# Sharing the first-layer ReLU of the last batch block between the Scalar and Vector engines

A Trainium2 kernel in raw Bass, reviewed for correctness before it was run.

## The reference

~~~python
import numpy as np
import jax
import jax.numpy as jnp
def _softmax(x, axis=-1):
    return jax.nn.softmax(x, axis=axis)
def _gelu(x):
    return jax.nn.gelu(x, approximate=True)
def _silu(x):
    return jax.nn.silu(x)
def _sigmoid(x):
    return jax.nn.sigmoid(x)
def _layernorm(x, axis=-1, eps=1e-05):
    m = jnp.mean(x, axis=axis, keepdims=True)
    v = jnp.var(x, axis=axis, keepdims=True)
    return (x - m) / jnp.sqrt(v + eps)
def _scatter_add(tgt, idx, src, axis=0):
    return tgt.at[idx].add(src)
def _segment_sum(src, seg, n):
    return jax.ops.segment_sum(src, seg, n)
kernel_name = 'mk_rec_standalone_d1_rec_r8_199663'
def setup_inputs(seed: int=0):
    np.random.seed(seed)
    _w = jnp.asarray
    def _rec_inputs():
        import jax
        import jax.numpy as jnp
        _rk = jax.random.key(seed)
        r_input_data = jax.random.uniform(jax.random.fold_in(_rk, 1), (1024, 12500), jnp.float32, 0.0, 1)
        return r_input_data
    r_input_data = _rec_inputs()
    def _L0_rec_setup():
        import jax, jax.numpy as jnp
        import numpy as np
        B, N_DIMS, EMBED_DIM = (1024, 12500, 16)
        H1, H2 = (128, 64)
        def _xavier(key, shape):
            fan_in, fan_out = (shape[-1], shape[-2] if len(shape) > 1 else shape[-1])
            lim = jnp.sqrt(6.0 / (fan_in + fan_out)).astype(jnp.float32)
            return jax.random.uniform(key, shape, jnp.float32, -lim, lim)
        key = jax.random.key(seed)
        ks = jax.random.split(key, 9)
        input_data = jax.random.uniform(ks[0], (B, N_DIMS), jnp.float32)
        W_lin = _xavier(ks[1], (1, N_DIMS))
        b_lin = jnp.zeros((1,), jnp.float32)
        factors = _xavier(ks[2], (N_DIMS, EMBED_DIM))
        W1 = _xavier(ks[3], (H1, EMBED_DIM))
        b1 = jnp.zeros((H1,), jnp.float32)
        W2 = _xavier(ks[4], (H2, H1))
        b2 = jnp.zeros((H2,), jnp.float32)
        W3 = _xavier(ks[5], (1, H2))
        b3 = jnp.zeros((1,), jnp.float32)
        return {'input_data': input_data, 'W_lin': W_lin, 'b_lin': b_lin, 'factors': factors, 'W1': W1, 'b1': b1, 'W2': W2, 'b2': b2, 'W3': W3, 'b3': b3}
    _L0_rec_all = _L0_rec_setup()
    _L0_rec_in = {k: v for k, v in _L0_rec_all.items() if k in ('W_lin', 'b_lin', 'factors', 'W1', 'b1', 'W2', 'b2', 'W3', 'b3')}
    del _L0_rec_all
    return {'r_input_data': r_input_data, 'L0_rec_W_lin': _L0_rec_in['W_lin'], 'L0_rec_b_lin': _L0_rec_in['b_lin'], 'L0_rec_factors': _L0_rec_in['factors'], 'L0_rec_W1': _L0_rec_in['W1'], 'L0_rec_b1': _L0_rec_in['b1'], 'L0_rec_W2': _L0_rec_in['W2'], 'L0_rec_b2': _L0_rec_in['b2'], 'L0_rec_W3': _L0_rec_in['W3'], 'L0_rec_b3': _L0_rec_in['b3']}
def reference(r_input_data, L0_rec_W_lin, L0_rec_b_lin, L0_rec_factors, L0_rec_W1, L0_rec_b1, L0_rec_W2, L0_rec_b2, L0_rec_W3, L0_rec_b3):
    import jax
    import jax.numpy as jnp
    def _L0_rec_ref(input_data, W_lin, b_lin, factors, W1, b1, W2, b2, W3, b3):
        import jax, jax.numpy as jnp
        import numpy as np
        B, N_DIMS, EMBED_DIM = (1024, 12500, 16)
        H1, H2 = (128, 64)
        def _xavier(key, shape):
            fan_in, fan_out = (shape[-1], shape[-2] if len(shape) > 1 else shape[-1])
            lim = jnp.sqrt(6.0 / (fan_in + fan_out)).astype(jnp.float32)
            return jax.random.uniform(key, shape, jnp.float32, -lim, lim)
        x_reg = input_data @ W_lin.T + b_lin
        emb = input_data @ factors
        sum_squared = jnp.square(emb.sum(axis=1))
        squared_sum = (jnp.square(input_data) @ jnp.square(factors)).sum(axis=1)
        h = jax.nn.relu(emb @ W1.T + b1)
        h = jax.nn.relu(h @ W2.T + b2)
        dnn_out = h @ W3.T + b3
        x = x_reg + 0.5 * (sum_squared - squared_sum)[:, None] + dnn_out
        x = 0.5 + jax.nn.sigmoid(x) * 5.0
        return x.squeeze()
    y = _L0_rec_ref(r_input_data, L0_rec_W_lin, L0_rec_b_lin, L0_rec_factors, L0_rec_W1, L0_rec_b1, L0_rec_W2, L0_rec_b2, L0_rec_W3, L0_rec_b3)
    return y
_drawn_inputs = setup_inputs
def setup_inputs(seed=0):
    import zlib
    import numpy as np
    out = dict(_drawn_inputs(seed))
    spreads = {'L0_rec_b1': (0.0, 2.0), 'L0_rec_b2': (0.0, 2.0)}
    factors = {'L0_rec_W2': 4.11,
     'r_input_data': 2.809,
     'L0_rec_W_lin': 8.0,
     'L0_rec_factors': 3.77,
     'L0_rec_W1': 4.883}
    for name, (base, spread) in spreads.items():
        noise = np.random.default_rng([zlib.crc32(name.encode()), seed]).standard_normal(out[name].shape)
        drawn = base * np.exp(spread * noise) if base else spread * noise
        out[name] = jnp.asarray(drawn.astype(out[name].dtype))
    for name, factor in factors.items():
        out[name] = (out[name] * factor).astype(out[name].dtype)
    return out
~~~

## The kernel before

This version passed the check below.

~~~python
from contextlib import ExitStack
import concourse.bass as bass
from concourse import mybir
ALU = mybir.AluOpType
ACT = mybir.ActivationFunctionType
AX = mybir.AxisListType
F32 = mybir.dt.float32
BF16 = mybir.dt.bfloat16
B, N, EMB = 1024, 12500, 16
H1, H2 = 128, 64
P = 128
LIN = EMB + 1
WZ = LIN + 1
REST = N % P
HALF = B // 2
CHUNKS = 8
RING = 4
ENDS = 32
ALL = (N - REST) // P
GROUPS = (ALL - 1) // CHUNKS
END_GROUPS = ENDS // CHUNKS
TOTAL = 2 * GROUPS - END_GROUPS
ROUNDS = (GROUPS // RING, (GROUPS - END_GROUPS) // RING)
W_END = ALL - ENDS
assert GROUPS % RING == 0 and (ALL - 1) % CHUNKS == 0 and END_GROUPS == RING
REST_K = 32
REST_SETS = -(-REST // REST_K)
REST_COLS = B // (P // REST_K)
BY_DVE = 3
BY_ACT = (3, 2)
PITCH = CHUNKS * HALF + 64
BLOCKS = ((0, 512), (512, 352), (864, 160))
LAST = len(BLOCKS) - 1
PIECES = ((1, 0, (4, 2), (4, 2)), (1, 12, (4, 1), (4, 1)), (1, 22, (3,), (3,)), (1, 28, (2,), (2,)),
          (2, 0, (2, 2), (2, 2)), (2, 8, (2, 2), (2, 2)), (2, 16, (2, 2), (2, 2)), (2, 24, (2, 1), (2, 1)),
          (2, 30, (1,), (1,)))
CLEAR = 256
C_W1 = 0
C_W2 = C_W1 + H1
C_B1 = C_W2 + H2
C_B2 = C_B1 + 1
C_W3 = C_B2 + 1
C_BLIN = C_W3 + 2
C_B3 = C_BLIN + 1
C_SE = C_B3 + 1
C_SX = C_SE + 1
C_HALF = C_SX + 1
C_ALL = C_HALF + 4
HD_P = ALL * LIN
HD_L = HD_P + C_ALL
HD = HD_L + REST_SETS * LIN
def fm_kernel(nc, head, x_first, x_rest, x_groups, x_end, out):
    with ExitStack() as ctx:
        def sb(name, shape, dt=F32):
            return ctx.enter_context(nc.sbuf_tensor(name, shape, dt))
        def bank(name):
            return ctx.enter_context(nc.psum_tensor(name, [P, HALF], F32))
        def sem(name):
            return ctx.enter_context(nc.semaphore(name))
        hd = sb("hd", [P, HD])
        xf = sb("xf", [P, B])
        xl = sb("xl", [P, REST_SETS, REST_COLS])
        xr = sb("xr", [P, RING, CHUNKS, HALF])
        sqf = sb("sqf", [P, B])
        sql = sb("sql", [P, REST_SETS, REST_COLS])
        sq = sb("sq", [P, RING, CHUNKS, HALF])
        fsq = sb("fsq", [P, ALL, EMB])
        fsql = sb("fsql", [P, REST_SETS, EMB])
        s_all = sb("s_all", [P, ALL])
        wr = sb("wr", [P, RING, CHUNKS, LIN])
        wz = sb("wz", [P, RING, CHUNKS, WZ])
        ws = sb("ws", [P, ENDS + 1 + REST_SETS, WZ])
        bias = sb("bias", [P, 1])
        zero = sb("zero", [P, HALF], BF16)
        lin = sb("lin", [P, B])
        rest = sb("rest", [P, BLOCKS[2][1]])
        qs = sb("qs", [P, BLOCKS[LAST][1]])
        h1 = sb("h1", [P, B])
        h2 = sb("h2", [P, HALF])
        gsq = sb("gsq", [P, B // 4])
        sg = sb("sg", [P, B // 4])
        y = sb("y", [P, B // 4])
        warm = sb("warm", [P, 1])
        w = hd[:, 0:HD_P].rearrange("p (c k) -> p c k", k=LIN)
        pr = hd[:, HD_P:HD_L]
        wl = hd[:, HD_L:HD].rearrange("p (c k) -> p c k", k=LIN)
        p_lin = [bank("p_lin0"), bank("p_lin1")]
        p_sq = bank("p_sq")
        p_tot = [bank("p_tot0"), bank("p_tot1")]
        p_h1 = [bank("p_h10"), bank("p_h11")]
        p_h2 = bank("p_h2")
        hd_landed = sem("hd_landed")
        first_landed = sem("first_landed")
        rest_landed = sem("rest_landed")
        x_landed = [sem(f"x_landed{s}") for s in range(RING)]
        end_landed = [sem(f"end_landed{i}") for i in range(len(PIECES))]
        y_stored = sem("y_stored")
        zero_set = sem("zero_set")
        pads_set = sem("pads_set")
        fsq_ready = sem("fsq_ready")
        s_ready = sem("s_ready")
        bias_ready = sem("bias_ready")
        ws_ready = sem("ws_ready")
        wr_ready = sem("wr_ready")
        wz_ready = sem("wz_ready")
        first_squared = sem("first_squared")
        rest_squared = sem("rest_squared")
        act_squared = sem("act_squared")
        dve_squared = sem("dve_squared")
        sq_used = sem("sq_used")
        act_end_squared = sem("act_end_squared")
        dve_end_squared = sem("dve_end_squared")
        rest_copied = sem("rest_copied")
        squares_done = sem("squares_done")
        qs_ready = sem("qs_ready")
        nb = range(len(BLOCKS))
        p_lin_done = [sem(f"p_lin_done{k}") for k in nb]
        lin_ready = [sem(f"lin_ready{k}") for k in nb]
        p_h1_done = [sem(f"p_h1_done{k}") for k in nb]
        h1a_ready = [sem(f"h1a_ready{k}") for k in nb]
        h1b_ready = [sem(f"h1b_ready{k}") for k in nb]
        p_h2_done = [sem(f"p_h2_done{k}") for k in nb]
        h2_ready = [sem(f"h2_ready{k}") for k in nb]
        p_es_done = [sem(f"p_es_done{k}") for k in nb]
        gsq_ready = [sem(f"gsq_ready{k}") for k in nb]
        p_tot_done = [sem(f"p_tot_done{k}") for k in nb]
        sg_ready = [sem(f"sg_ready{k}") for k in nb]
        y_ready = [sem(f"y_ready{k}") for k in nb]
        block = ctx.enter_context(nc.Block())
        def half(h):
            return slice(h * HALF, (h + 1) * HALF)
        def cols(k):
            c, n = BLOCKS[k]
            return slice(c, c + n)
        def part(k, u):
            c, n = BLOCKS[k]
            return slice(c + u * n // 2, c + (u + 1) * n // 2)
        def row(k):
            c, n = BLOCKS[k]
            return slice(c // 2, (c + n) // 2)
        def quarter(k, q):
            c, n = BLOCKS[k]
            return slice(c + q * n // 4, c + (q + 1) * n // 4)
        def line(k):
            c, n = BLOCKS[k]
            return slice(c // 4, (c + n) // 4)
        def tot_bank(k):
            return p_tot[k % 2]
        def end_bank(k):
            return p_lin[k % 2]
        def width(i):
            return BLOCKS[PIECES[i][0]][1]
        def piece(a, i, c, n):
            at = ENDS * (BLOCKS[PIECES[i][0]][0] - HALF)
            return a[:, at + c * width(i):at + (c + n) * width(i)]
        xe = xr[:, :].rearrange("p s c b -> p (s c b)")
        sq_end = sq[:, :].rearrange("p s c b -> p (s c b)")
        def chunks(i):
            return sum(PIECES[i][2]) + sum(PIECES[i][3])
        def last_slot(i):
            k, c = PIECES[i][:2]
            return (ENDS * (BLOCKS[k][0] - HALF) + (c + chunks(i)) * BLOCKS[k][1] - 1) // (CHUNKS * HALF)
        def act_count(i, j):
            return sum(len(q[2]) for q in PIECES[:i]) + j + 1
        def dve_count(i, j):
            return sum(len(q[3]) for q in PIECES[:i]) + j + 1
        @block.sync
        def _(sp):
            sp.dma_start(hd[:, :], head).then_inc(hd_landed, 16)
            sp.dma_start(xf[:, :], x_first).then_inc(first_landed, 16)
            sp.dma_start(xl[:, :, :].rearrange("p c b -> p (c b)"), x_rest).then_inc(rest_landed, 16)
            for s in range(RING):
                sp.dma_start(xr[:, s].rearrange("p c b -> p (c b)"), x_groups[s, :, 0:CHUNKS * HALF]).then_inc(x_landed[s], 16)
            with sp.Fori(1, sum(ROUNDS)) as r:
                for s in range(RING):
                    sp.wait_ge(sq_used, RING * r + s + 1)
                    sp.dma_start(xr[:, s].rearrange("p c b -> p (c b)"),
                                 x_groups[bass.ds(RING * r + s, 1), :, 0:CHUNKS * HALF].rearrange("g p n -> (g p) n")
                                 ).then_inc(x_landed[s], 16)
            at = 0
            for i in range(len(PIECES)):
                c, n = PIECES[i][1], chunks(i)
                rows = x_end[at:at + P * n * width(i)].rearrange("(p m) -> p m", p=P)
                sp.wait_ge(sq_used, TOTAL + last_slot(i) + 1)
                sp.dma_start(piece(xe, i, c, n), rows).then_inc(end_landed[i], 16)
                at += P * n * width(i)
            for k in range(len(BLOCKS)):
                sp.wait_ge(y_ready[k], 1)
                sp.dma_start(out[cols(k)].rearrange("(q b) -> q b", q=4), y[0:P:32, line(k)]).then_inc(y_stored, 16)
            sp.wait_ge(y_stored, 16 * len(BLOCKS))
        @block.gpsimd
        def _(pool):
            nc.gpsimd.memset(wz[:, :, :, :], 0.0).then_inc(pads_set, 1)
            nc.gpsimd.memset(ws[:, :, :], 0.0).then_inc(pads_set, 1)
            pool.wait_ge(hd_landed, 16)
            pool.wait_ge(pads_set, 2)
            pool.wait_ge(s_ready, 1)
            nc.gpsimd.tensor_copy(ws[:, 0, LIN:WZ], s_all[:, 0:1]).then_inc(ws_ready, 1)
            nc.gpsimd.tensor_copy(ws[:, 1:ENDS + 1, LIN:WZ].rearrange("p c k -> p (c k)"),
                                  s_all[:, W_END:ALL]).then_inc(ws_ready, 1)
            def place(g, s, at):
                pool.wait_ge(sq_used, g + 1)
                nc.gpsimd.tensor_copy(wr[:, bass.ds(s, 1), :, :].rearrange("p s c k -> p (s c) k"),
                                      w[:, bass.ds(at, CHUNKS), :]).then_inc(wr_ready, 1)
                nc.gpsimd.tensor_copy(wz[:, bass.ds(s, 1), :, LIN:WZ].rearrange("p s c k -> p (s c k)"),
                                      s_all[:, bass.ds(at, CHUNKS)]).then_inc(wz_ready, 1)
            with pool.Fori(0, ROUNDS[0]) as r:
                with pool.Fori(0, RING) as s:
                    place(RING * r + s, s, 1 + CHUNKS * (RING * r + s))
            with pool.Fori(0, ROUNDS[1]) as r:
                with pool.Fori(0, RING) as s:
                    place(GROUPS + RING * r + s, s, 1 + CHUNKS * (RING * r + s))
        @block.scalar
        def _(act):
            act.wait_ge(zero_set, 1)
            nc.scalar.activation(warm[:, :], zero[:, 0:1], ACT.Sigmoid)
            act.wait_ge(first_landed, 16)
            nc.scalar.activation(sqf[:, :], xf[:, :], ACT.Square).then_inc(first_squared, 1)
            def squares(r, s):
                act.wait_ge(x_landed[s], 16 * (r + 1))
                act.wait_ge(sq_used, RING * r + s + 1)
                c = BY_DVE
                for n in BY_ACT:
                    nc.scalar.activation(sq[:, s, c:c + n, :], xr[:, s, c:c + n, :],
                                         ACT.Square).then_inc(act_squared, 1)
                    c += n
            def square_end(i, j=0):
                c = PIECES[i][1] + sum(PIECES[i][2][:j])
                n = PIECES[i][2][j]
                if j == 0:
                    act.wait_ge(end_landed[i], 16)
                nc.scalar.activation(piece(sq_end, i, c, n), piece(xe, i, c, n),
                                     ACT.Square).then_inc(act_end_squared, 1)
            def copy_lin(k, u):
                nc.scalar.copy(lin[:, part(k, u)], p_lin[k][:, u * BLOCKS[k][1] // 2:(u + 1) * BLOCKS[k][1] // 2]
                               ).then_inc(lin_ready[k], 1)
            def layer1(k, n):
                act.wait_ge(p_h1_done[k], 1)
                c = BLOCKS[k][0]
                nc.scalar.activation(h1[:, c:c + n], p_h1[0][:, 0:n], ACT.Relu,
                                     bias=pr[:, C_B1:C_B1 + 1]).then_inc(h1a_ready[k], 1)
            def embedding_square(k):
                act.wait_ge(p_es_done[k], 1)
                nc.scalar.activation(gsq[:, line(k)], tot_bank(k)[:, line(k)], ACT.Square).then_inc(gsq_ready[k], 1)
            def sigmoid(k):
                act.wait_ge(p_tot_done[k], 1)
                nc.scalar.activation(sg[:, line(k)], tot_bank(k)[:, line(k)], ACT.Sigmoid,
                                     bias=bias[:, :]).then_inc(sg_ready[k], 1)
            with act.Fori(0, ROUNDS[0]) as r:
                for s in range(RING):
                    squares(r, s)
            act.wait_ge(sq_used, RING + GROUPS)
            copy_lin(0, 0)
            copy_lin(0, 1)
            layer1(0, BLOCKS[0][1] // 2)
            embedding_square(0)
            act.wait_ge(bias_ready, 1)
            sigmoid(0)
            with act.Fori(ROUNDS[0], sum(ROUNDS)) as r:
                for s in range(RING):
                    squares(r, s)
            square_end(0, 0)
            square_end(0, 1)
            square_end(1, 0)
            square_end(1, 1)
            square_end(2)
            square_end(3)
            square_end(4, 0)
            act.wait_ge(p_lin_done[1], 1)
            copy_lin(1, 0)
            copy_lin(1, 1)
            nc.scalar.copy(rest[:, :], p_lin[1][:, BLOCKS[1][1]:HALF]).then_inc(rest_copied, 1)
            embedding_square(1)
            square_end(4, 1)
            layer1(1, BLOCKS[1][1])
            square_end(5, 0)
            square_end(5, 1)
            square_end(6, 0)
            square_end(6, 1)
            square_end(7, 0)
            square_end(7, 1)
            square_end(8)
            sigmoid(1)
            embedding_square(2)
            act.wait_ge(squares_done, 1)
            nc.scalar.copy(qs[:, :], p_sq[:, 0:BLOCKS[LAST][1]]).then_inc(qs_ready, 1)
            sigmoid(2)
        @block.vector
        def _(dve):
            nc.vector.memset(zero[:, :], 0.0).then_inc(zero_set, 1)
            dve.wait_ge(hd_landed, 16)
            nc.vector.scalar_tensor_tensor(fsq[:, :, :], w[:, :, 0:EMB], -0.5, w[:, :, 0:EMB],
                                           ALU.mult, ALU.mult).then_inc(fsq_ready, 1)
            nc.vector.scalar_tensor_tensor(fsql[:, :, :], wl[:, :, 0:EMB], -0.5, wl[:, :, 0:EMB],
                                           ALU.mult, ALU.mult).then_inc(fsq_ready, 1)
            dve.wait_ge(fsq_ready, 2)
            nc.vector.tensor_reduce(s_all[:, :], fsq[:, :, :], AX.X, ALU.add).then_inc(s_ready, 1)
            dve.wait_ge(pads_set, 2)
            nc.vector.tensor_reduce(ws[:, ENDS + 1:, LIN:WZ].rearrange("p c k -> p (c k)"), fsql[:, :, :], AX.X, ALU.add
                                    ).then_inc(s_ready, 1)
            nc.vector.tensor_tensor(bias[:, :], pr[:, C_BLIN:C_BLIN + 1], pr[:, C_B3:C_B3 + 1],
                                    ALU.add).then_inc(bias_ready, 1)
            dve.wait_ge(rest_landed, 16)
            nc.vector.tensor_tensor(sql[:, :, :], xl[:, :, :], xl[:, :, :], ALU.mult).then_inc(rest_squared, 1)
            def squares(r, s):
                dve.wait_ge(x_landed[s], 16 * (r + 1))
                dve.wait_ge(sq_used, RING * r + s + 1)
                nc.vector.tensor_tensor(sq[:, s, 0:BY_DVE, :], xr[:, s, 0:BY_DVE, :], xr[:, s, 0:BY_DVE, :],
                                        ALU.mult).then_inc(dve_squared, 1)
            def square_end(i, j=0):
                c = PIECES[i][1] + sum(PIECES[i][2]) + sum(PIECES[i][3][:j])
                n = PIECES[i][3][j]
                if j == 0:
                    dve.wait_ge(end_landed[i], 16)
                nc.vector.tensor_tensor(piece(sq_end, i, c, n), piece(xe, i, c, n), piece(xe, i, c, n),
                                        ALU.mult).then_inc(dve_end_squared, 1)
            def copy_block(k):
                dve.wait_ge(p_lin_done[k], 1)
                nc.vector.tensor_tensor(lin[:, cols(k)], end_bank(k)[:, 0:BLOCKS[k][1]], rest[:, :],
                                        ALU.add).then_inc(lin_ready[k], 1)
            def layer1(k, bank, n):
                at = BLOCKS[k][0] + BLOCKS[k][1] - n
                nc.vector.tensor_scalar(h1[:, at:at + n], bank[:, 0:n], pr[:, C_B1:C_B1 + 1], 0.0,
                                        ALU.add, ALU.max).then_inc(h1b_ready[k], 1)
            def layer2(k):
                dve.wait_ge(p_h2_done[k], 1)
                nc.vector.tensor_scalar(h2[:, row(k)], p_h2[:, row(k)], pr[:, C_B2:C_B2 + 1], 0.0,
                                        ALU.add, ALU.max).then_inc(h2_ready[k], 1)
            def scale(k):
                dve.wait_ge(sg_ready[k], 1)
                nc.vector.tensor_scalar(y[:, line(k)], sg[:, line(k)], 5.0, 0.5,
                                        ALU.mult, ALU.add).then_inc(y_ready[k], 1)
            with dve.Fori(0, ROUNDS[0]) as r:
                for s in range(RING):
                    squares(r, s)
            dve.wait_ge(p_h1_done[0], 2)
            layer1(0, p_h1[1], BLOCKS[0][1] // 2)
            layer2(0)
            scale(0)
            with dve.Fori(ROUNDS[0], sum(ROUNDS)) as r:
                for s in range(RING):
                    squares(r, s)
            square_end(0, 0)
            square_end(0, 1)
            square_end(1, 0)
            square_end(1, 1)
            square_end(2)
            square_end(3)
            square_end(4, 0)
            square_end(4, 1)
            square_end(5, 0)
            square_end(5, 1)
            square_end(6, 0)
            layer2(1)
            square_end(6, 1)
            square_end(7, 0)
            square_end(7, 1)
            dve.wait_ge(rest_copied, 1)
            copy_block(2)
            square_end(8)
            scale(1)
            dve.wait_ge(p_h1_done[2], 1)
            layer1(2, p_h1[1], BLOCKS[2][1])
            layer2(2)
            scale(2)
        @block.tensor
        def _(pe):
            def add_mm(out, lhsT, rhs):
                return nc.tensor.matmul(out, lhsT, rhs, start=False, stop=False, skip_group_check=True)
            def clear(ps):
                return nc.tensor.matmul(ps, zero[:, 0:P], zero[:, 0:ps.shape[1]], start=True, stop=False,
                                        skip_group_check=True)
            pe.wait_ge(zero_set, 1)
            for ps in (*p_lin, p_sq, *p_tot):
                for c in range(0, HALF, CLEAR):
                    mm = clear(ps[:, c:c + CLEAR])
            mm.then_inc(sq_used, RING)
            def quad(ps, t, m, c, n):
                return ps[32 * (t % 4):32 * (t % 4) + m, c:c + n]
            pe.wait_ge(hd_landed, 16)
            pe.wait_ge(first_landed, 16)
            for h in range(2):
                add_mm(quad(p_lin[h], 0, LIN, 0, HALF), w[:, 0, :], xf[:, half(h)])
            def remainder(m, weights, rhs):
                for c in range(REST_SETS):
                    for t in range(P // REST_K):
                        rows = slice(REST_K * t, REST_K * (t + 1))
                        h, at = divmod(REST_COLS * t, HALF)
                        add_mm(quad(p_lin[h], t, m, at, REST_COLS), weights[rows, c, :], rhs[rows, c, :])
            pe.wait_ge(rest_landed, 16)
            remainder(LIN, wl, xl)
            pe.wait_ge(ws_ready, 1)
            pe.wait_ge(first_squared, 1)
            for h in range(2):
                add_mm(quad(p_lin[h], 2, WZ, 0, HALF), ws[:, 0, :], sqf[:, half(h)])
            pe.wait_ge(s_ready, 2)
            pe.wait_ge(rest_squared, 1)
            remainder(WZ, ws[:, ENDS + 1:, :], sql)
            def multiply(r, s, h):
                pe.wait_ge(x_landed[s], 16 * (r + 1))
                pe.wait_ge(wr_ready, RING * r + s + 1)
                for c in range(CHUNKS):
                    add_mm(quad(p_lin[h], c, LIN, 0, HALF), wr[:, s, c, :], xr[:, s, c, :])
            def add_squares(r, s, h):
                g = RING * r + s
                pe.wait_ge(wz_ready, g + 1)
                pe.wait_ge(dve_squared, g + 1)
                pe.wait_ge(act_squared, len(BY_ACT) * g + 1)
                for c in range(BY_DVE + BY_ACT[0]):
                    add_mm(quad(p_lin[h], c, WZ, 0, HALF), wz[:, s, c, :], sq[:, s, c, :])
                pe.wait_ge(act_squared, len(BY_ACT) * g + 2)
                for c in range(BY_DVE + BY_ACT[0], CHUNKS):
                    mm = add_mm(quad(p_lin[h], c, WZ, 0, HALF), wz[:, s, c, :], sq[:, s, c, :])
                mm.then_inc(sq_used, 1)
            def multiply_end(i):
                k, c0 = PIECES[i][:2]
                bank = end_bank(k)
                pe.wait_ge(end_landed[i], 16)
                for c in range(c0, c0 + chunks(i)):
                    mm = add_mm(quad(bank, c, LIN, 0, width(i)), w[:, W_END + c, :], piece(xe, i, c, 1))
                return mm
            def squares_end(i, c, n):
                k = PIECES[i][0]
                bank = p_sq if k == LAST else end_bank(k)
                for j in range(c, c + n):
                    mm = add_mm(quad(bank, j, WZ, 0, width(i)), ws[:, 1 + j, :], piece(sq_end, i, j, 1))
                return mm
            def act_squares_end(i, j=0):
                pe.wait_ge(act_end_squared, act_count(i, j))
                return squares_end(i, PIECES[i][1] + sum(PIECES[i][2][:j]), PIECES[i][2][j])
            def dve_squares_end(i, j=0):
                pe.wait_ge(dve_end_squared, dve_count(i, j))
                return squares_end(i, PIECES[i][1] + sum(PIECES[i][2]) + sum(PIECES[i][3][:j]), PIECES[i][3][j])
            def add_squares_end(i):
                for j in range(len(PIECES[i][2])):
                    act_squares_end(i, j)
                    mm = dve_squares_end(i, j)
                return mm
            def first_layer(bank, n, rhs):
                for t in range(4):
                    mm = nc.tensor.matmul(bank[32 * t:32 * t + 32, 0:n], pr[:, C_W1 + 32 * t:C_W1 + 32 * t + 32], rhs,
                                          start=True, stop=True, skip_group_check=True)
                return mm
            def layer1(k):
                for u in range(2):
                    pe.wait_ge(lin_ready[k], u + 1)
                    first_layer(p_h1[u], BLOCKS[k][1] // 2, lin[:, part(k, u)]).then_inc(p_h1_done[k], 1)
            def embedding_sum(k):
                for q in range(4):
                    mm = nc.tensor.matmul(tot_bank(k)[32 * q:32 * q + 1, line(k)], pr[:, C_SE:C_SE + 1],
                                          lin[:, quarter(k, q)], start=True, stop=False, skip_group_check=True)
                mm.then_inc(p_es_done[k], 1)
            def linear(k):
                pe.wait_ge(gsq_ready[k], 1)
                for q in range(4):
                    nc.tensor.matmul(tot_bank(k)[32 * q:32 * q + 1, line(k)], pr[:, C_SX:C_SX + 1],
                                     lin[:, quarter(k, q)], start=True, stop=False, skip_group_check=True)
            def embedding_square(k):
                for q in range(4):
                    add_mm(tot_bank(k)[32 * q:32 * q + 1, line(k)], pr[:, C_HALF + q:C_HALF + q + 1], gsq[:, line(k)])
            def layer2(k):
                if k:
                    pe.wait_ge(h2_ready[k - 1], 1)
                for t in range(4):
                    mm = nc.tensor.matmul(p_h2[32 * t:32 * t + 32, row(k)],
                                          pr[:, C_W2 + t % 2 * 32:C_W2 + t % 2 * 32 + 32], h1[:, part(k, t // 2)],
                                          start=True, stop=True, skip_group_check=True)
                mm.then_inc(p_h2_done[k], 1)
            def layer3(k):
                pe.wait_ge(h2_ready[k], 1)
                c, n = BLOCKS[k]
                for q in range(4):
                    at = c // 2 + q % 2 * n // 4
                    mm = add_mm(tot_bank(k)[32 * q:32 * q + 1, line(k)], pr[:, C_W3 + q // 2:C_W3 + q // 2 + 1],
                                h2[:, at:at + n // 4])
                mm.then_inc(p_tot_done[k], 1)
            with pe.Fori(0, ROUNDS[0]) as r:
                for s in range(RING):
                    multiply(r, s, 0)
                    add_squares(r, s, 0)
            layer1(0)
            clear(p_lin[0][:, 0:BLOCKS[2][1]])
            embedding_sum(0)
            pe.wait_ge(h1a_ready[0], 1)
            pe.wait_ge(h1b_ready[0], 1)
            layer2(0)
            linear(0)
            embedding_square(0)
            layer3(0)
            with pe.Fori(ROUNDS[0], sum(ROUNDS)) as r:
                for s in range(RING):
                    multiply(r, s, 1)
                    add_squares(r, s, 1)
            pe.wait_ge(ws_ready, 2)
            for i in range(3):
                multiply_end(i)
                add_squares_end(i)
            multiply_end(3)
            add_squares_end(3).then_inc(p_lin_done[1], 1)
            multiply_end(4)
            act_squares_end(4, 0)
            dve_squares_end(4, 0)
            dve_squares_end(4, 1)
            pe.wait_ge(lin_ready[1], 2)
            embedding_sum(1)
            pe.wait_ge(h1a_ready[0], 1)
            first_layer(p_h1[0], BLOCKS[1][1], lin[:, cols(1)]).then_inc(p_h1_done[1], 1)
            linear(1)
            embedding_square(1)
            multiply_end(5)
            dve_squares_end(5, 0)
            pe.wait_ge(h1a_ready[1], 1)
            layer2(1)
            act_squares_end(4, 1)
            multiply_end(6)
            act_squares_end(5, 0)
            dve_squares_end(5, 1)
            act_squares_end(5, 1)
            multiply_end(7)
            multiply_end(8).then_inc(p_lin_done[2], 1)
            layer3(1)
            add_squares_end(6)
            pe.wait_ge(lin_ready[2], 1)
            pe.wait_ge(h1b_ready[0], 1)
            first_layer(p_h1[1], BLOCKS[2][1], lin[:, cols(2)]).then_inc(p_h1_done[2], 1)
            add_squares_end(7)
            pe.wait_ge(sg_ready[0], 1)
            embedding_sum(2)
            add_squares_end(8).then_inc(squares_done, 1)
            pe.wait_ge(h1b_ready[2], 1)
            layer2(2)
            linear(2)
            embedding_square(2)
            pe.wait_ge(qs_ready, 1)
            n = BLOCKS[2][1] // 4
            for q in range(4):
                add_mm(tot_bank(2)[32 * q:32 * q + 1, line(2)], pr[:, C_SX:C_SX + 1], qs[:, q * n:(q + 1) * n])
            layer3(2)
def kernel(r_input_data, L0_rec_W_lin, L0_rec_b_lin, L0_rec_factors, L0_rec_W1, L0_rec_b1, L0_rec_W2, L0_rec_b2,
           L0_rec_W3, L0_rec_b3):
    import numpy as np
    import concourse.bacc as bacc
    from concourse.bass_utils import run_bass_kernel_spmd
    f32 = np.float32
    xT = np.asarray(r_input_data).T
    x_first = np.ascontiguousarray(xT[:P])
    rest = np.zeros((REST_SETS * REST_K, B), f32)
    rest[:REST] = xT[P:P + REST]
    x_rest = np.ascontiguousarray(rest.reshape(REST_SETS, REST_K, P // REST_K, REST_COLS).transpose(2, 1, 0, 3).reshape(P, -1))
    chunks = xT[P + REST:].reshape(ALL - 1, P, B)
    x_groups = np.zeros((TOTAL, P, PITCH), f32)
    for g in range(TOTAL):
        h, c = g // GROUPS, CHUNKS * (g % GROUPS)
        x_groups[g, :, :CHUNKS * HALF] = chunks[c:c + CHUNKS, :, h * HALF:(h + 1) * HALF].transpose(1, 0, 2).reshape(P, -1)
    ends = chunks[ALL - 1 - ENDS:]
    x_end = np.concatenate([ends[c:c + sum(a) + sum(d), :, BLOCKS[k][0]:sum(BLOCKS[k])].transpose(1, 0, 2).ravel()
                            for k, c, a, d in PIECES])
    wrow = np.concatenate([np.asarray(L0_rec_factors), np.asarray(L0_rec_W_lin).T], axis=1)
    head = np.zeros((P, HD), f32)
    head[:, :LIN] = wrow[:P]
    head[:, LIN:HD_P] = wrow[P + REST:].reshape(ALL - 1, P, LIN).transpose(1, 0, 2).reshape(P, -1)
    for r in range(REST):
        head[r % REST_K::REST_K, HD_L + r // REST_K * LIN:HD_L + (r // REST_K + 1) * LIN] = wrow[P + r]
    params = head[:, HD_P:HD_L]
    for t in range(4):
        params[32 * t:32 * t + EMB, C_W1:C_W1 + H1] = np.asarray(L0_rec_W1).T
        params[32 * t:32 * t + EMB, C_SE] = 1.0
        params[32 * t + EMB:32 * t + EMB + 2, C_SX] = 1.0
        params[32 * t, C_HALF + t] = 0.5
    params[:, C_W2:C_W2 + H2] = np.asarray(L0_rec_W2).T
    params[:, C_B1] = np.asarray(L0_rec_b1)
    for u in range(2):
        params[u * H2:(u + 1) * H2, C_B2] = np.asarray(L0_rec_b2)
        params[u * H2:(u + 1) * H2, C_W3 + u] = np.asarray(L0_rec_W3)[0]
    params[:, C_BLIN] = np.asarray(L0_rec_b_lin)
    params[:, C_B3] = np.asarray(L0_rec_b3)
    arrays = {"head": head, "x_first": x_first, "x_rest": x_rest, "x_groups": x_groups, "x_end": x_end}
    nc = bacc.Bacc("TRN2", target_bir_lowering=False, num_devices=1)
    args = [nc.dram_tensor(f"in_{name}", a.shape, F32, kind="ExternalInput").ap() for name, a in arrays.items()]
    out = nc.dram_tensor("out_y", (B,), F32, kind="ExternalOutput").ap()
    fm_kernel(nc, *args, out)
    r = run_bass_kernel_spmd(nc, [{f"in_{name}": a for name, a in arrays.items()}], core_ids=[0])
    return r.results[0]["out_y"]
~~~

## The change

The last block of 160 batch columns sits on the kernel's tail, where its 128-row first layer was evacuated from PSUM by the Vector engine alone. The change gives the first 80 columns to the Scalar engine as a Relu activation with bias and leaves the other 80 to the Vector engine as add-then-max. The two halves should run side by side and shorten the tail. The tensor engine now waits for both halves before it starts the second layer of that block.

~~~diff
--- before.py
+++ after.py
@@ -147,8 +147,10 @@
         def tot_bank(k):
             return p_tot[k % 2]
         def end_bank(k):
             return p_lin[k % 2]
+        def h1_bank(k):
+            return p_h1[1 if k == LAST else 0]
         def width(i):
             return BLOCKS[PIECES[i][0]][1]
         def piece(a, i, c, n):
             at = ENDS * (BLOCKS[PIECES[i][0]][0] - HALF)
@@ -236,9 +238,9 @@
                                ).then_inc(lin_ready[k], 1)
             def layer1(k, n):
                 act.wait_ge(p_h1_done[k], 1)
                 c = BLOCKS[k][0]
-                nc.scalar.activation(h1[:, c:c + n], p_h1[0][:, 0:n], ACT.Relu,
+                nc.scalar.activation(h1[:, c:c + n], h1_bank(k)[:, 0:n], ACT.Relu,
                                      bias=pr[:, C_B1:C_B1 + 1]).then_inc(h1a_ready[k], 1)
             def embedding_square(k):
                 act.wait_ge(p_es_done[k], 1)
                 nc.scalar.activation(gsq[:, line(k)], tot_bank(k)[:, line(k)], ACT.Square).then_inc(gsq_ready[k], 1)
@@ -280,8 +282,9 @@
             square_end(7, 0)
             square_end(7, 1)
             square_end(8)
             sigmoid(1)
+            layer1(2, BLOCKS[2][1] // 2)
             embedding_square(2)
             act.wait_ge(squares_done, 1)
             nc.scalar.copy(qs[:, :], p_sq[:, 0:BLOCKS[LAST][1]]).then_inc(qs_ready, 1)
             sigmoid(2)
@@ -317,11 +320,11 @@
             def copy_block(k):
                 dve.wait_ge(p_lin_done[k], 1)
                 nc.vector.tensor_tensor(lin[:, cols(k)], end_bank(k)[:, 0:BLOCKS[k][1]], rest[:, :],
                                         ALU.add).then_inc(lin_ready[k], 1)
-            def layer1(k, bank, n):
+            def layer1(k, bank, c, n):
                 at = BLOCKS[k][0] + BLOCKS[k][1] - n
-                nc.vector.tensor_scalar(h1[:, at:at + n], bank[:, 0:n], pr[:, C_B1:C_B1 + 1], 0.0,
+                nc.vector.tensor_scalar(h1[:, at:at + n], bank[:, c:c + n], pr[:, C_B1:C_B1 + 1], 0.0,
                                         ALU.add, ALU.max).then_inc(h1b_ready[k], 1)
             def layer2(k):
                 dve.wait_ge(p_h2_done[k], 1)
                 nc.vector.tensor_scalar(h2[:, row(k)], p_h2[:, row(k)], pr[:, C_B2:C_B2 + 1], 0.0,
@@ -333,9 +336,9 @@
             with dve.Fori(0, ROUNDS[0]) as r:
                 for s in range(RING):
                     squares(r, s)
             dve.wait_ge(p_h1_done[0], 2)
-            layer1(0, p_h1[1], BLOCKS[0][1] // 2)
+            layer1(0, p_h1[1], 0, BLOCKS[0][1] // 2)
             layer2(0)
             scale(0)
             with dve.Fori(ROUNDS[0], sum(ROUNDS)) as r:
                 for s in range(RING):
@@ -359,9 +362,9 @@
             copy_block(2)
             square_end(8)
             scale(1)
             dve.wait_ge(p_h1_done[2], 1)
-            layer1(2, p_h1[1], BLOCKS[2][1])
+            layer1(2, p_h1[1], BLOCKS[2][1] // 2, BLOCKS[2][1] // 2)
             layer2(2)
             scale(2)
         @block.tensor
         def _(pe):
@@ -526,8 +529,9 @@
             add_squares_end(7)
             pe.wait_ge(sg_ready[0], 1)
             embedding_sum(2)
             add_squares_end(8).then_inc(squares_done, 1)
+            pe.wait_ge(h1a_ready[2], 1)
             pe.wait_ge(h1b_ready[2], 1)
             layer2(2)
             linear(2)
             embedding_square(2)
~~~

## The check

The check is the build for the chip, then a run in the instruction-level simulator with its race detector on. The run must end, and the outputs must be finite and agree with the reference within bounds. The ways it can end:

A. it passes
B. a data race: two accesses to the same memory (SBUF, PSUM or DRAM) that nothing orders, a PSUM bank conflict among them
C. a semaphore race: a wait that different increments can meet, or an increment or clear that is not ordered with a wait and can change what the wait sees
D. deadlock or hang: instructions wait on each other for ever, whether the build finds the cycle, the simulator stops, or the run times out
E. NaN or inf turns up in an output or on the way
F. wrong values: finite, but they differ from the reference by more than the check allows
G. a read of memory that was never written or still holds another tile's data, or an access out of bounds
H. the build refuses the kernel: no space, an operand or instruction that the hardware rules do not allow, or a check of the builder such as low-precision accumulation
I. the chip stops the program with an error

## The review, before the run

**Indices.** `BLOCKS[2]` is (864, 160).
- ACT runs `layer1(2, 80)`, which reads `h1_bank(2)[:, 0:80]` (that is `p_h1[1]`) and writes `h1[:, 864:944]`.
- DVE runs `layer1(2, p_h1[1], 80, 80)`. Here `at` = 864 + 160 - 80 = 944, so it reads bank columns 80:160 and writes `h1[:, 944:1024]`.
- The SBUF writes are disjoint and cover the block. They match `part(2, 0)` and `part(2, 1)` in `layer2(2)`.
- `h1_bank` still gives `p_h1[0]` for blocks 0 and 1. The DVE call for block 0 passes `c` = 0, so it is unchanged.

**Reads of h1.** PE now waits on `h1a_ready[2]` and `h1b_ready[2]`, each incremented once by its own engine. Both halves are covered.

**Semaphores.** `p_h1_done[2]` gets one increment from `first_layer(p_h1[1], BLOCKS[2][1], ...)`. Two engines wait for 1 and nothing clears it, so there is no ambiguity.

**Deadlock.** ACT now blocks on `p_h1_done[2]` before `embedding_square(2)`.
- PE reaches that `first_layer` after `add_squares_end(6)`, `lin_ready[2]` and `h1b_ready[0]`.
- Piece 6's ACT squares come earlier in ACT's program.
- `lin_ready[2]` comes from `copy_block(2)`, which needs `rest_copied` (earlier in ACT) and `p_lin_done[2]` (earlier in PE).
- `p_es_done[2]` and `squares_done` need squares that ACT and DVE have already issued, and `sg_ready[0]`, which ACT gave earlier in `sigmoid(0)`.
- DVE's `scale(1)` needs `sg_ready[1]`, which ACT gives before its new wait.

No cycle exists.

**PSUM reuse.** PE overwrites `p_h1[1]` for block 2 after `h1b_ready[0]`, and DVE was the only reader of that bank in block 0. Nothing writes the bank afterwards. ACT and DVE each wait for the matmuls, so write-before-read is safe.

**Numerics.** Relu(x + b1) and max(x + b1, 0) agree. Block 0 already mixes the two forms.

**Least trusted place: the two reads of `p_h1[1]`.** ACT issues `nc.scalar.activation(h1[:, c:c + n], h1_bank(k)[:, 0:n], ...)` and DVE issues `nc.vector.tensor_scalar(h1[:, at:at + n], bank[:, c:c + n], ...)`. Both read the same 2 KiB bank on all 128 partitions.
- Columns 0:80 are bytes 0–319 and columns 80:160 are bytes 320–639, so the bytes are disjoint but the bank and all four quadrants are shared.
- Each engine is released by the same `p_h1_done[2]` >= 1. No wait on `h1a_ready[2]` appears in the DVE stream, and none on `h1b_ready[2]` in the ACT stream.
- The only nearby edge is `sg_ready[1]`, from ACT's `sigmoid(1)` to DVE's `scale(1)`. It precedes both reads and orders neither against the other.
- Overlap is also likely in time. ACT goes from `sigmoid(1)` straight into its half, while DVE does one 88-column `scale(1)` first. Each PSUM read of 80 columns costs about 200 ns by the engines' cycle tables.

The Trainium skill's PSUM page says two different engines may not access one bank and quadrant at once. It counts a ScalarE read against a VectorE read, even on disjoint columns, and gives PSUM_COLLISION with bad reads as the result.

The rest of the kernel respects this rule. Block 0 gives `p_h1[0]` to ACT and `p_h1[1]` to DVE. The last block's squares go to `p_sq` while DVE reads `p_lin[0]`. No other bank has ACT and DVE reads left unordered, so the earlier pass sets no precedent for this pair.

A safe form would put the two 80-column halves in `p_h1[0]` and `p_h1[1]`. The first bank is free by then, since PE has already waited on `h1a_ready[1]`.

The remaining doubt is whether the detector reports a read against a read. If it looks only at pairs with a write, the run would pass.

Chances: A 0.17, B 0.77, C 0.01, D 0.01, E 0.005, F 0.01, G 0.005, H 0.01, I 0.01.

Forecast: B

## The result

The version failed with a data race.

~~~text
PsumBankConflict: PSUM bank conflict (core 0): Activation READ(p_h11) and the earlier DVE READ(p_h11) both use PSUM bank 6, partitions 0-31, and nothing orders them: the earlier instruction is DVE instruction #49 and engine Activation is only synchronized with DVE instructions through #46. Two engines may not access one 2048-byte PSUM bank within the same 32-partition quadrant at the same time, reads included and whether or not their bytes overlap (here partitions 0-127 on DVE and 0-127 on Activation): the bank is one single-ported RAM per partition and the hardware does not arbitrate. On trn2 the NEFF runs to completion and NRT reports TRAINIUM_NC_ERROR_TYPE_PSUM_COLLISION (NRT_EXEC_COMPLETED_WITH_ERR, code 1004), a colliding read can return corrupted data and a colliding Activation or DVE write is mostly dropped; measured for every pairing of a PE write, an Activation read or write and a DVE read or write in one block, clean across quadrants and across banks. Order the two with a semaphore wait, or put them on different banks. (neuron-cc's scheduler fences such pairs, in a pass concourse does not run; Tile serializes the accesses to each PSUM bank.)
Prior Instruction I-489 : DVE TensorScalarPtr wait:S[p_h1_done2]>=1 out=[dt.float32@h1_set+944:[[1024, 128], [1, 80]]] in=[dt.float32@p_h11_set+80:[[512, 128], [1, 80]], dt.float32@hd_set+1841:[[1904, 128], [1, 1]], 0] op0=AluOpType.add reverse0=False op1=AluOpType.max reverse1=False apply_transpose=False is_tensor_scalar_addr=False is_scalar_tensor_tensor=False is_tensor_tensor_scan=False negate_second_output=False  update:S[h1b_ready2]++1
Current Instruction I-365 : ACT Activation wait:S[p_h1_done2]>=1 out=[dt.float32@h1_set+864:[[1024, 128], [1, 80]]] in=[dt.float32@p_h11_set:[[512, 128], [1, 80]], dt.float32@hd_set+1841:[[1904, 128], [1, 1]], 1, 0] func=ActivationFunctionType.Relu  update:S[h1a_ready2]++1
~~~

## The repair

A later version passed the same check. Against the failing version:

~~~diff
--- before.py
+++ after.py
@@ -148,8 +148,6 @@
             return p_tot[k % 2]
         def end_bank(k):
             return p_lin[k % 2]
-        def h1_bank(k):
-            return p_h1[1 if k == LAST else 0]
         def width(i):
             return BLOCKS[PIECES[i][0]][1]
         def piece(a, i, c, n):
@@ -239,7 +237,7 @@
             def layer1(k, n):
                 act.wait_ge(p_h1_done[k], 1)
                 c = BLOCKS[k][0]
-                nc.scalar.activation(h1[:, c:c + n], h1_bank(k)[:, 0:n], ACT.Relu,
+                nc.scalar.activation(h1[:, c:c + n], p_h1[0][:, 0:n], ACT.Relu,
                                      bias=pr[:, C_B1:C_B1 + 1]).then_inc(h1a_ready[k], 1)
             def embedding_square(k):
                 act.wait_ge(p_es_done[k], 1)
@@ -321,9 +319,10 @@
                 dve.wait_ge(p_lin_done[k], 1)
                 nc.vector.tensor_tensor(lin[:, cols(k)], end_bank(k)[:, 0:BLOCKS[k][1]], rest[:, :],
                                         ALU.add).then_inc(lin_ready[k], 1)
-            def layer1(k, bank, c, n):
-                at = BLOCKS[k][0] + BLOCKS[k][1] - n
-                nc.vector.tensor_scalar(h1[:, at:at + n], bank[:, c:c + n], pr[:, C_B1:C_B1 + 1], 0.0,
+            def layer1(k):
+                dve.wait_ge(p_h1_done[k], 2)
+                n = BLOCKS[k][1] // 2
+                nc.vector.tensor_scalar(h1[:, part(k, 1)], p_h1[1][:, 0:n], pr[:, C_B1:C_B1 + 1], 0.0,
                                         ALU.add, ALU.max).then_inc(h1b_ready[k], 1)
             def layer2(k):
                 dve.wait_ge(p_h2_done[k], 1)
@@ -336,8 +335,7 @@
             with dve.Fori(0, ROUNDS[0]) as r:
                 for s in range(RING):
                     squares(r, s)
-            dve.wait_ge(p_h1_done[0], 2)
-            layer1(0, p_h1[1], 0, BLOCKS[0][1] // 2)
+            layer1(0)
             layer2(0)
             scale(0)
             with dve.Fori(ROUNDS[0], sum(ROUNDS)) as r:
@@ -362,8 +360,7 @@
             copy_block(2)
             square_end(8)
             scale(1)
-            dve.wait_ge(p_h1_done[2], 1)
-            layer1(2, p_h1[1], BLOCKS[2][1] // 2, BLOCKS[2][1] // 2)
+            layer1(2)
             layer2(2)
             scale(2)
         @block.tensor
@@ -446,7 +443,7 @@
                 return mm
             def layer1(k):
                 for u in range(2):
-                    pe.wait_ge(lin_ready[k], u + 1)
+                    pe.wait_ge(lin_ready[k], 1 if k == LAST else u + 1)
                     first_layer(p_h1[u], BLOCKS[k][1] // 2, lin[:, part(k, u)]).then_inc(p_h1_done[k], 1)
             def embedding_sum(k):
                 for q in range(4):
@@ -523,9 +520,8 @@
             multiply_end(8).then_inc(p_lin_done[2], 1)
             layer3(1)
             add_squares_end(6)
-            pe.wait_ge(lin_ready[2], 1)
             pe.wait_ge(h1b_ready[0], 1)
-            first_layer(p_h1[1], BLOCKS[2][1], lin[:, cols(2)]).then_inc(p_h1_done[2], 1)
+            layer1(2)
             add_squares_end(7)
             pe.wait_ge(sg_ready[0], 1)
             embedding_sum(2)
~~~

## Which parts matter

Each of these was run through the same check:

- only the part of the repair at lines 242 to 242 (from `nc.scalar.activation(h1[:, c:c + n], h1_bank(k)[:, 0:n], ACT.Relu,`) of the failing version: gave wrong values ("output 0 (1024,): relative error 3.079e-02 (under 2e-2 is asked for); farthest at (905,): 0.5 for 5.106184959411621")
- only the part of the repair at lines 449 to 528 (from `pe.wait_ge(lin_ready[k], u + 1)`) of the failing version: failed with a data race ("PsumBankConflict: PSUM bank conflict (core 0): DVE READ(p_h11) and the earlier PE WRITE(p_h11) both use PSUM bank 6, partitions 0-31, and nothing orders them: the earlier instruction is PE instruction #536 and engine DVE is only synchronized with PE instructions through #535. Two engines may not access one 2048-byte PSUM bank within the same 32-partition quadrant at the same time, reads included and whether or not their bytes overlap (here partitions 0-31 on PE and 0-127 on DVE): the bank is one single-ported RAM per partition and the hardware does not a")
- the repair without its part at lines 151 to 152 (from `def h1_bank(k):`) of the failing version: passed the check
- the repair without its part at lines 449 to 528 (from `pe.wait_ge(lin_ready[k], u + 1)`) of the failing version: deadlocked ("DeadlockException: Deadlock detected! / simulate(): machine quiescent with 9 timeline(s) still parked — deadlock: /   core 0 I-1054: parked on SemWait { wait: SyncWait { sync_type: semaphore, id: 149, ant_name: Some("h1b_ready2"), wait_mode: sem_ge_imm, wait_value: Some(1), wait_reg: None }, receive_overhead_ns: 12 }")

## Why

**The fault.** The change makes two engines read one PSUM bank with no order between them. PE writes the whole last block with one call, `first_layer(p_h1[1], BLOCKS[2][1], lin[:, cols(2)]).then_inc(p_h1_done[2], 1)`, so all 160 columns lie in `p_h1[1]`.

`h1_bank(2)` sends ACT to that bank for columns 0:80. The call `layer1(2, p_h1[1], BLOCKS[2][1] // 2, BLOCKS[2][1] // 2)` sends DVE to columns 80:160. Both reads cover partitions 0-127, so they share every quadrant. The bytes are disjoint, but the rule goes by bank and quadrant.

**Why nothing orders them.** Both instructions print the same wait, `wait:S[p_h1_done2]>=1`. One PE increment releases both, and neither stream waits for the other's read.

The message says ACT is synchronized with DVE only through #46, while the read is #49. Counting back in DVE's code, with waits folded into instructions as the printout shows, `layer1` is #49, `scale(1)` is #48, `square_end(8)` is #47 and `copy_block(2)` is #46. That fits: PE waited on `lin_ready[2]` before the first layer, so `p_h1_done[2]` carries ACT's knowledge as far as `copy_block(2)`. This numbering is inferred, not printed.

**What the repair does.** It gives each engine its own bank.
- PE's `layer1(2)` puts columns 864:944 in `p_h1[0]` and 944:1024 in `p_h1[1]`, and increments `p_h1_done[2]` twice.
- ACT reads `p_h1[0][:, 0:n]` after the first increment. DVE reads `p_h1[1][:, 0:n]` after `dve.wait_ge(p_h1_done[k], 2)`.
- `p_h1[0]` is free by then: before `layer2(1)`, PE waited on `h1a_ready[1]`, which follows ACT's block 1 read.

This is a cure, since the two reads no longer share a bank.

**What the runs of parts show.**
- Only line 242: ACT moves to `p_h1[0]`. The conflict is no longer what is reported, but PE still writes block 2 only to `p_h1[1]`. ACT then finds block 1's first layer in `p_h1[0]`. The values are wrong, farthest at 905, inside ACT's 864:944.
- Only lines 449 to 528: PE now writes two banks, but DVE still waits for 1. That count is reached after the first half, so DVE's read of `p_h1[1]` is unordered with the second half's writes. The message names a PE write on partitions 0-31, which fits the first matmul of that half.
- Repair without lines 449 to 528: PE's single `first_layer`, earlier in its code, gives one increment. DVE then waits at 2 for an increment that no line gives. Later in its code PE waits on `h1b_ready[2]`, which only that blocked DVE instruction would raise. The cause is a missing increment.
- Repair without lines 151 to 152: passes. Deleting `h1_bank` is tidying.

**What is not settled.** The DVE edits were not run alone or left out alone. The wait `1 if k == LAST else u + 1` was not isolated either. By the code it is needed, because `copy_block(2)` raises `lin_ready[2]` once and a wait for 2 would never pass.

A wait by DVE on `h1a_ready[2]` before its read should also order the pair, but it would put the two halves one after the other (not run).

## On a chip

It can do harm on a chip. The Trainium skill's page "PSUM — Partial Sum Buffer" reports a ScalarE read overlapping a VectorE read in one bank and quadrant as PSUM_COLLISION (status 1004) with colliding readers mostly getting wrong data (less of it for smaller footprints), disjoint columns included. The tool message names the same error and says a colliding read can return corrupted data. Whether these two 80-column reads would overlap in time on a given run is not shown.

## The review in hindsight

The forecast of B was right, and it named the pair the tool printed. The deciding step was to stop at "the bytes are disjoint but the bank and all four quadrants are shared" and then look for an edge between the two engines. The review found that each engine "is released by the same `p_h1_done[2]` >= 1". It also rejected the one tempting edge, `sg_ready[1]`, because that precedes both reads.

Its doubt, whether the detector reports a read against a read, is answered by the message: "reads included and whether or not their bytes overlap".

Its suggested form, one half in each `p_h1` bank, is the form that passed. The sketch left out the counts that go with it. Two PE calls make two increments, so DVE must wait for 2, while `lin_ready[2]` is still raised only once. The part runs show that changing the writer alone fails, and so does changing everything but the writer.

## What to carry to other kernels

When work on one PSUM tile is split between ScalarE and VectorE, check bank and 32-partition quadrant, not columns: two reads of one bank and quadrant, released by the same semaphore wait and with no other edge between the two engines, are unordered and conflict. Give each engine its own bank, or make one wait for the other. When the split moves to two banks, change the writer, each reader's bank and the semaphore counts together; in the runs above partial moves gave stale values, a write against a read, or a wait for an increment that never came.
